# A change to a kernel

A Trainium2 kernel in Tile for eight cores. Each change is traced through the code before it is run; then its result is given, and at the end why.

## The inputs

From the reference program:

~~~python
kernel_name = 'mk_metaformer_d1_conv_nchw96_r2_35d614'
~~~

The reference program's inputs, by name, type and shape, before any split over the cores:

~~~text
x: bfloat16 [4, 48, 128, 128]
L0_conv_w_pc: bfloat16 [12, 12, 3, 3]
L0_conv_w_in: bfloat16 [254, 48, 1, 1]
L0_conv_fft_w: bfloat16 [254, 1, 1, 8, 5]
L0_conv_w_out: bfloat16 [48, 127, 1, 1]
L0_ffn_W1: bfloat16 [192, 48]
L0_ffn_b1: bfloat16 [192]
L0_ffn_W2: bfloat16 [48, 192]
L0_ffn_b2: bfloat16 [48]
~~~

## The kernel

This version passes the check below.

~~~python
import numpy as np
import concourse.bass as bass
from concourse import mybir
from concourse.libnrt import PhysicalAddress, logical_to_physical_core_id
from concourse.replica_groups import get_dma_mask_from_physical
ACT = mybir.ActivationFunctionType
ALU = mybir.AluOpType
AX = mybir.AxisListType
F32, F16, BF16, U16 = mybir.dt.float32, mybir.dt.float16, mybir.dt.bfloat16, mybir.dt.uint16
NODE = 128
MAGIC = float(2**31)
GS = 16.0
def input_shard_spec():
    return {"x": (("core_a", "core_b"), None, None, None)}
def _basis():
    n = np.arange(8)
    B, idx, seen = [], [], set()
    for k1 in range(8):
        for k2 in range(8):
            if (k1, k2) in seen:
                continue
            m = ((-k1) % 8, (-k2) % 8)
            seen |= {(k1, k2), m}
            ph = 2 * np.pi * (k1 * n[:, None] + k2 * n[None, :]) / 8
            kk = (k1, k2) if k2 <= 4 else m
            c, s = np.cos(ph).ravel(), np.sin(ph).ravel()
            B.append(c / np.linalg.norm(c))
            idx.append(kk)
            if m != (k1, k2):
                B.append(s / np.linalg.norm(s))
                idx.append(kk)
    return np.array(B), idx
def _constants():
    B, idx = _basis()
    F = np.zeros((8, 2, 8, 2, 64))
    for p in range(2):
        F[:, p, :, p, :] = B.T.reshape(8, 8, 64)
    F = F.reshape(128, 128)
    G = F.T * GS
    sel = np.zeros((128, 128))
    for f, (a, b) in enumerate(idx):
        for p in range(2):
            if b in (0, 4):
                sel[a * 5 + b, p * 64 + f] += 0.5 / GS
                sel[((-a) % 8) * 5 + b, p * 64 + f] += 0.5 / GS
            else:
                sel[a * 5 + b, p * 64 + f] += 1.0 / GS
    C = 48 * np.eye(48) - 1
    Cm = np.zeros((128, 96))
    Cm[0:48, 0:48] = C
    Cm[64:112, 48:96] = C
    msk = np.zeros((128, 8))
    ex = np.zeros((128, 128))
    for e in range(2):
        for k in range(48):
            msk[e * 64 + k, e * 4 + k // 12] = 1
            ex[k % 12, e * 64 + k] = 1
    return np.concatenate([Cm, np.eye(128), ex, msk, F, G, sel], axis=1).astype(np.float16)
def kernel(tc, ins, outs):
    nc = tc.nc
    x, out = ins["x"], outs[0]
    V, S, P, T = nc.vector, nc.scalar, nc.gpsimd, nc.tensor
    cdata = _constants()
    cdram = nc.inline_tensor(cdata, name="kconst")
    mk = np.zeros((2, 128, 2), np.float32)
    mk[1, 112:, 0] = 1.0
    mk[0, :16, 1] = 1.0
    mdram = nc.inline_tensor(mk, name="kmask")
    zdram = nc.inline_tensor(np.zeros((16, 2048), np.float32), name="kzero")
    with (
        tc.sbuf_pool(name="persist", bufs=1) as pp,
        tc.sbuf_pool(name="work", bufs=2) as wp,
        tc.psum_pool(name="ps", bufs=1) as ps,
    ):
        def bank(tag="m"):
            return ps.tile([128, 512], F32, name=tag, tag=tag, bufs={"z": 2, "ab": 3, "d": 1, "m": 2}[tag])
        def after(later, earlier):
            tc.add_manual_dep(later.ins, earlier.ins.name,
                              mybir.DependencyInfo(mybir.DependencyClass.NoSync, mybir.DependencyReason.DATA),
                              reason="accumulation groups of one bank in turn")
        pid = nc.sync.partition_id()
        half = nc.sync.snap(pid % 2)
        xr = pp.tile([128, 4, 8, 8, 16], BF16, name="xr")
        xs = pp.tile([128, 4, 8, 8, 16], BF16, name="xs")
        xh = pp.tile([48, 8, 8, 16], BF16, name="xh")
        masks = pp.tile([128, 2], F32, name="masks")
        cs = pp.tile([128, cdata.shape[1]], F16, name="cs")
        V.memset(xh[:], 0.0)
        NC1 = 96 + 128 + 128 + 8
        nc.scalar.dma_start(out=cs[:, 0:NC1], in_=cdram[:, 0:NC1])
        for p in (48, 112):
            nc.scalar.dma_start(out=xr[p:p + 16].rearrange("p q r w c -> p (q r w c)").bitcast(F32), in_=zdram[:, :])
        xv = x[0, :, bass.ds(half * 64, 64), :].rearrange("c (q s r) w -> c q s (r w)", q=4, s=2)
        for q0, q1 in ((0, 1), (1, 2), (2, 4)):
            for s in range(2):
                nc.sync.dma_start(out=xr[s * 64:s * 64 + 48, q0:q1].rearrange("p q r w c -> p q (r w c)"),
                                  in_=xv[:, q0:q1, s])
        for r in (0, 7):
            nc.sync.dma_start(out=xh[:, :, r, :],
                              in_=x[0, :, bass.ds(64 - half, 1), :].rearrange("c r (w k) -> c (r w) k", k=16))
        nc.sync.dma_start(out=masks[:], in_=mdram[bass.ds(half, 1), :, :].rearrange("o p k -> (o p) k"))
        Cm, I, Ex, Msk = cs[:, 0:96], cs[:, 96:224], cs[:, 224:352], cs[:, 352:360]
        Fm, Gm, Sel = cs[:, 360:488], cs[:, 488:616], cs[:, 616:744]
        wi = pp.tile([128, 2, 48], BF16, name="wi")
        fw = pp.tile([128, 2, 40], BF16, name="fw")
        wo = pp.tile([48, 128], BF16, name="wo")
        w1a = pp.tile([128, 48], BF16, name="w1a")
        w1c = pp.tile([64, 48], BF16, name="w1c")
        w2 = pp.tile([48, 192], BF16, name="w2")
        wpc = pp.tile([12, 12, 9], BF16, name="wpc")
        b1r = pp.tile([1, 192], BF16, name="b1r")
        b2r = pp.tile([1, 48], BF16, name="b2r")
        P.memset(wo[:, 96:128], 0.0)
        w_in, fft, w_out = ins["L0_conv_w_in"], ins["L0_conv_fft_w"], ins["L0_conv_w_out"]
        W1, b1, W2, b2 = ins["L0_ffn_W1"], ins["L0_ffn_b1"], ins["L0_ffn_W2"], ins["L0_ffn_b2"]
        w_in2 = w_in[:, :, :, :].rearrange("o c a b -> o (c a b)")
        fft2 = fft[:, :, :, :, :].rearrange("o a b r c -> o (a b r c)")
        nc.scalar.dma_start(out=wpc[:], in_=ins["L0_conv_w_pc"][:, :, :, :].rearrange("o i a b -> o i (a b)"))
        nc.scalar.dma_start(out=cs[:, NC1:], in_=cdram[:, NC1:])
        for h in range(2):
            nc.gpsimd.dma_start(out=wi[:, h, :], in_=w_in2[126 * h:126 * h + 128, :])
            nc.gpsimd.dma_start(out=fw[:, h, :], in_=fft2[126 * h:126 * h + 128, :])
        nc.scalar.dma_start(out=wo[:, 0:127], in_=w_out[:, :, :, :].rearrange("o c a b -> o (c a b)"))
        nc.scalar.dma_start(out=w1a[:], in_=W1[0:128, :])
        nc.scalar.dma_start(out=w1c[:], in_=W1[128:192, :])
        nc.scalar.dma_start(out=w2[:], in_=W2[:, :])
        nc.scalar.dma_start(out=b1r[:], in_=b1[:].rearrange("(o p) -> o p", o=1))
        nc.scalar.dma_start(out=b2r[:], in_=b2[:].rearrange("(o p) -> o p", o=1))
        def quant(dst, src):
            V.tensor_scalar(out=dst.bitcast(U16), in0=src.bitcast(U16), scalar1=MAGIC, scalar2=MAGIC,
                            op0=ALU.add, op1=ALU.subtract)
        xt = pp.tile([128, 4, 8, 2, 64], F16, name="xt")
        xt12 = pp.tile([128, 960], F16, name="xt12")
        P.memset(xt[:, :, :, :, 48:64], 0.0)
        x12 = xt12[:].rearrange("p (w g c) -> p w g c", w=8, g=10)
        ss = pp.tile([128, 80], F32, name="ss1")
        rst = pp.tile([128, 80], F32, name="rst1")
        neghalf = pp.tile([128, 16], F32, name="neghalf")
        eps1 = pp.tile([128, 1], F32, name="eps1")
        dummy = pp.tile([128, 2], F32, name="dummy")
        V.memset(eps1[:], 2304.0e-6)
        V.memset(neghalf[:], -0.5)
        S.activation(out=dummy[:, 0:1], in_=eps1[:], func=ACT.Sqrt)
        def rstd1(k):
            S.activation(out=rst[:, k], in_=ss[:, k], func=ACT.Sqrt, bias=eps1[:], scale=1.0 / 48)
            V.reciprocal(out=rst[:, k], in_=rst[:, k])
        def ln1(q):
            V.tensor_copy(out=xs[:, q].rearrange("p w r c -> p r w c"), in_=xr[:, q])
            dps = []
            for w0 in (0, 4):
                dp = bank()
                dps.append(dp)
                for j in range(4):
                    T.matmul(dp[:, j * 96:(j + 1) * 96], lhsT=xs[:, q, w0 + j].rearrange("p r c -> p (r c)"), rhs=Cm,
                             start=True, stop=True)
                k0 = q * 16 + w0 * 2
                sq = wp.tile([128, 384], F32, name="sq", bufs=4)
                S.activation(out=sq[:], in_=dp[:, 0:384], func=ACT.Square)
                V.tensor_reduce(out=ss[:, k0:k0 + 8], in_=sq[:].rearrange("p (k c) -> p k c", c=48), axis=AX.X, op=ALU.add)
            rstd1(slice(q * 16, q * 16 + 16))
            for w0, dp in zip((0, 4), dps):
                k0 = q * 16 + w0 * 2
                d4 = dp[:, 0:384].rearrange("p (w s c) -> p w s c", w=4, s=2)
                r4 = rst[:, k0:k0 + 8].rearrange("p (w s) -> p w s", s=2).unsqueeze(3)
                V.tensor_tensor(out=x12[:, w0:w0 + 4, 1 + 2 * q:3 + 2 * q, :], in0=d4[:, :, :, 0:12],
                                in1=r4.to_broadcast([128, 4, 2, 12]), op=ALU.mult)
                V.tensor_tensor(out=xt[:, q, w0:w0 + 4, :, 12:48], in0=d4[:, :, :, 12:48],
                                in1=r4.to_broadcast([128, 4, 2, 36]), op=ALU.mult)
        def ln1_halo():
            xhp = bank()
            for w in range(8):
                T.matmul(xhp[:, w * 48:(w + 1) * 48], lhsT=xh[:, w].rearrange("p r c -> p (r c)"), rhs=Cm[0:48, 0:48],
                         start=True, stop=True)
            sq = wp.tile([128, 384], F32, name="sq", bufs=4)
            S.activation(out=sq[:], in_=xhp[:, 0:384], func=ACT.Square)
            V.tensor_reduce(out=ss[:, 64:72], in_=sq[:].rearrange("p (w c) -> p w c", w=8), axis=AX.X, op=ALU.add)
            rstd1(slice(64, 72))
            for e in range(2):
                rm = pp.tile([128, 8], F32, name=f"rm{e}")
                V.tensor_scalar(out=rm[:], in0=rst[:, 64:72], scalar1=masks[:, e:e + 1], scalar2=None, op0=ALU.mult)
                V.tensor_tensor(out=x12[:, :, 9 * e, :],
                                in0=xhp[:, 0:384].rearrange("p (w c) -> p w c", w=8)[:, :, 0:12],
                                in1=rm[:].unsqueeze(2).to_broadcast([128, 8, 12]), op=ALU.mult)
        wblk = pp.tile([128, 9, 2, 64], F16, name="wblk")
        P.memset(wblk[:], 0.0)
        w12 = pp.tile([12, 9, 12], F16, name="w12")
        def conv_weights():
            wa = bank()
            for t in range(9):
                T.matmul(wa[0:12, t * 12:(t + 1) * 12], lhsT=wpc[:, :, t], rhs=I[0:12, 0:12], start=True, stop=True)
            V.tensor_copy(out=w12[:].rearrange("p t o -> p (t o)"), in_=wa[0:12, 0:108])
            wb = bank()
            T.matmul(wb[:, 0:108], lhsT=Ex[0:12, :], rhs=w12[:].rearrange("p t o -> p (t o)"), start=True, stop=True)
            for e in range(2):
                V.tensor_tensor(
                    out=wblk[:, :, e, 0:48].rearrange("p t (g o) -> p t g o", g=4),
                    in0=wb[:, 0:108].rearrange("p (t o) -> p t o", o=12).unsqueeze(2).to_broadcast([128, 9, 4, 12]),
                    in1=Msk[:, e * 4:e * 4 + 4].unsqueeze(1).unsqueeze(3).to_broadcast([128, 9, 4, 12]), op=ALU.mult)
        XPs, cvs = [], []
        for h in range(2):
            XPs.append(pp.tile([128, 6, 130], F16, name=f"XP{h}"))
            cvs.append(pp.tile([128, 8, 64], F16, name=f"cv{h}"))
            P.memset(XPs[h][:], 0.0)
        def conv(h):
            XP, cv = XPs[h], cvs[h]
            for w0 in (0, 4):
                tp = bank()
                prev = None
                for j in range(4):
                    b = (w0 + j) * 120 + (1 + 4 * h) * 12
                    for e in range(2):
                        rows = slice(e * 64, e * 64 + 48)
                        c0 = j * 96
                        own = (16, 96, 0, 80) if e == 0 else (0, 80, 48, 128)
                        halo = (0, 16, -12, 112, 128) if e == 0 else (80, 96, 12, 0, 16)
                        m = T.matmul(tp[rows, c0 + own[0]:c0 + own[1]], lhsT=xt12[:, b:b + 48],
                                     rhs=I[:, own[2]:own[3]], start=True, stop=True)
                        T.matmul(tp[rows, c0 + halo[0]:c0 + halo[1]], lhsT=xt12[:, b + halo[2]:b + halo[2] + 48],
                                 rhs=I[:, halo[3]:halo[4]], start=True, stop=True)
                for e in range(2):
                    rows = slice(e * 64, e * 64 + 48)
                    S.copy(out=XP[rows, :, 1 + w0 * 16:65 + w0 * 16].rearrange("p r (w c) -> p w r c", c=16),
                           in_=tp[rows, 0:384].rearrange("p (w r c) -> p w r c", w=4, r=6))
            cp = bank()
            for t in range(9):
                dy, dx = t // 3, t % 3
                T.matmul(cp[:], lhsT=wblk[:, t].rearrange("p e c -> p (e c)"),
                         rhs=XP[:, dy:dy + 4, dx:dx + 128], start=t == 0, stop=t == 8)
            S.copy(out=cv[:].rearrange("p w (r c) -> p r w c", r=4),
                   in_=cp[:].rearrange("p (r w c) -> p r w c", r=4, w=8))
            tb = bank()
            for w in range(8):
                for e in range(2):
                    T.matmul(tb[e * 64:e * 64 + 64, w * 48:w * 48 + 48], lhsT=cv[:, w], rhs=I[:, e * 64:e * 64 + 48],
                             start=True, stop=True)
            for k in range(2):
                S.copy(out=xt[:, 2 * h + k, :, :, 0:12],
                       in_=tb[:, 0:384].rearrange("p (w k s c) -> p k w s c", w=8, k=2, s=2)[:, k])
        WinT = pp.tile([128, 2, 2, 128], F16, name="WinT")
        fwT = pp.tile([40, 2, 128], F16, name="fwT")
        Wf = pp.tile([128, 256], F32, name="Wf")
        woT = pp.tile([128, 2, 128], F16, name="woT")
        cwT = pp.tile([128, 48], F16, name="cwT")
        w1r = pp.tile([128, 3, 128], F16, name="w1r")
        W1T = pp.tile([128, 3, 128], F16, name="W1T")
        w2r = pp.tile([128, 3, 128], F16, name="w2r")
        W2T = pp.tile([128, 3, 128], F16, name="W2T")
        bq = pp.tile([128, 3], F32, name="bq")
        b16 = pp.tile([128, 3], F16, name="b16")
        for t in (WinT, woT, w1r, w2r, fwT, b16):
            P.memset(t[:], 0.0)
        def weights_a():
            wps = bank()
            for d in range(2):
                r = slice(d * 64, d * 64 + 48)
                for h in range(2):
                    T.matmul(wps[r, h * 128:h * 128 + 127], lhsT=wi[:, h, :], rhs=I[:, h:h + 127], start=True, stop=True)
                V.tensor_copy(out=WinT[r, d, :, 0:127],
                              in_=wps[r, 0:256].rearrange("p (h c) -> p h c", h=2)[:, :, 0:127])
            fps = bank()
            for h in range(2):
                T.matmul(fps[0:40, h * 128:h * 128 + 127], lhsT=fw[:, h, :], rhs=I[:, h:h + 127], start=True, stop=True)
            V.tensor_copy(out=fwT[:, :, 0:127], in_=fps[0:40, 0:256].rearrange("p (h c) -> p h c", h=2)[:, :, 0:127])
            fps2 = bank()
            T.matmul(fps2[:, 0:256], lhsT=Sel[0:40, :], rhs=fwT[:].rearrange("p h c -> p (h c)"), start=True, stop=True)
            V.tensor_copy(out=Wf[:], in_=fps2[:, 0:256])
        def weights_b():
            wps = bank()
            T.matmul(wps[:, 0:48], lhsT=wo[:, :], rhs=I[0:48, 0:48], start=True, stop=True)
            T.matmul(wps[:, 64:112], lhsT=wo[:, :], rhs=Cm[0:48, 0:48], start=True, stop=True)
            S.mul(out=woT[:, 0, 0:48], in_=wps[:, 0:48], mul=GS)
            S.mul(out=woT[:, 1, 64:112], in_=wps[:, 0:48], mul=GS)
            S.mul(out=cwT[:], in_=wps[:, 64:112], mul=GS)
            w1p, w2p, bp = bank(), bank(), bank()
            T.matmul(w2p[:, 0:48], lhsT=w2[:, 0:128], rhs=I[0:48, 0:48], start=True, stop=True)
            T.matmul(bp[:, 0:1], lhsT=b1r[:, 0:128], rhs=I[0:1, 0:1], start=True, stop=True)
            for d in range(2):
                r, rf = slice(d * 64, d * 64 + 48), slice(d * 64, d * 64 + 64)
                T.matmul(w1p[r, 0:128], lhsT=w1a[:], rhs=I, start=True, stop=True)
                T.matmul(w1p[r, 128:192], lhsT=w1c[:], rhs=I[0:64, 0:64], start=True, stop=True)
                S.copy(out=w1r[r, d, :], in_=w1p[r, 0:128])
                S.copy(out=w1r[r, 2, d * 64:d * 64 + 64], in_=w1p[r, 128:192])
                T.matmul(w2p[rf, 64:112], lhsT=w2[:, 128:192], rhs=I[0:48, 0:48], start=True, stop=True)
                S.copy(out=w2r[:, d, d * 64:d * 64 + 48], in_=w2p[:, 0:48])
                S.copy(out=w2r[rf, 2, d * 64:d * 64 + 48], in_=w2p[rf, 64:112])
                T.matmul(bp[rf, 1:2], lhsT=b1r[:, 128:192], rhs=I[0:1, 0:1], start=True, stop=True)
                T.matmul(bp[r, 2:3], lhsT=b2r[:, :], rhs=I[0:1, 0:1], start=True, stop=True)
                S.copy(out=b16[r, 2:3], in_=bp[r, 2:3])
            S.copy(out=b16[:, 0:2], in_=bp[:, 0:2])
            quant(W1T[:], w1r[:])
            quant(W2T[:], w2r[:])
            quant(b16[:], b16[:])
            V.tensor_copy(out=bq[:], in_=b16[:])
        tqs = []
        for k in range(3):
            tqs.append(pp.tile([128, 4, 2, 64], F16, name=f"tq{k}"))
            P.memset(tqs[k][:, :, :, 48:64], 0.0)
        XF, zf, g, dps, rs2, tT, h16, hq, yb, obs = {}, {}, {}, {}, {}, {}, {}, {}, {}, {}
        xsf = xs[:].rearrange("p q w r c -> p (q w) (r c)")
        xtf = xt[:].rearrange("p q w s c -> p (q w) (s c)")
        def dft(u):
            fp = bank()
            for j in range(4):
                T.matmul(fp[:, j * 128:(j + 1) * 128], lhsT=xtf[:, u * 4 + j], rhs=Fm, start=True, stop=True)
            XF[u] = wp.tile([128, 4, 128], F16, name="XF")
            S.copy(out=XF[u][:].rearrange("p w f -> p (w f)"), in_=fp[:])
            zf[u] = wp.tile([128, 4, 2, 256], F16, name="zf")
            g[u] = wp.tile([128, 2, 4, 128], F16, name="g", bufs=4)
        def spec(u, j):
            zp = bank("z")
            T.matmul(zp[:], lhsT=XF[u][:, j, :], rhs=WinT[:].rearrange("p s h c -> p (s h c)"), start=True, stop=True)
            V.tensor_tensor(out=zf[u][:, j], in0=zp[:].rearrange("p (s c) -> p s c", s=2),
                            in1=Wf[:].unsqueeze(1).to_broadcast([128, 2, 256]), op=ALU.mult)
        def gate(u, s):
            ap_, bp_ = bank("ab"), bank("ab")
            for k, t in ((0, ap_), (1, bp_)):
                for j in range(4):
                    T.matmul(t[:, j * 128:(j + 1) * 128], lhsT=zf[u][:, j, s, k * 128:k * 128 + 128], rhs=Gm,
                             start=True, stop=True)
            ga = wp.tile([128, 512], F16, name="ga")
            S.activation(out=ga[:], in_=ap_[:], func=ACT.Gelu)
            V.scalar_tensor_tensor(out=g[u][:, s].rearrange("p w k -> p (w k)"), in0=bp_[:],
                                   scalar=1.0 / GS, in1=ga[:], op0=ALU.mult, op1=ALU.mult)
        def ln2_stats(u):
            dp = dps[u] = bank("d")
            prev = None
            for j in range(4):
                for s in range(2):
                    c0 = j * 96 + s * 48
                    m0 = T.matmul(dp[:, c0:c0 + 48], lhsT=xsf[:, u * 4 + j], rhs=Cm[:, s * 48:s * 48 + 48],
                                  start=True, stop=False)
                    m1 = T.matmul(dp[:, c0:c0 + 48], lhsT=g[u][:, s, j], rhs=cwT[:], start=False, stop=True)
                    if prev is not None:
                        after(m0, prev)
                    prev = m1
            sq2 = wp.tile([128, 384], F32, name="sq2")
            ss2 = wp.tile([128, 8], F32, name="ss2")
            rs2[u] = wp.tile([128, 8], F32, name="rs2")
            S.activation(out=sq2[:], in_=dp[:, 0:384], func=ACT.Square)
            V.tensor_reduce(out=ss2[:], in_=sq2[:].rearrange("p (k c) -> p k c", c=48), axis=AX.X, op=ALU.add)
            P.tensor_scalar(out=rs2[u][:], in0=ss2[:], scalar1=1.0 / 48, scalar2=2304.0e-5, op0=ALU.mult, op1=ALU.add)
            P.tensor_tensor(out=rs2[u][:], in0=rs2[u][:], in1=neghalf[:, 0:8], op=ALU.pow)
        def ln2_norm(u):
            tn = wp.tile([128, 4, 2, 48], F16, name="tn")
            V.tensor_tensor(out=tn[:], in0=dps[u][:, 0:384].rearrange("p (w s c) -> p w s c", w=4, s=2),
                            in1=rs2[u][:].rearrange("p (w s) -> p w s", s=2).unsqueeze(3).to_broadcast([128, 4, 2, 48]),
                            op=ALU.mult)
            quant(tqs[u % 3][:, :, :, 0:48], tn[:])
        def ffn_in(u):
            tp = bank()
            for j in range(4):
                T.matmul(tp[:, j * 128:(j + 1) * 128], lhsT=tqs[u % 3][:, j].rearrange("p s c -> p (s c)"), rhs=I,
                         start=True, stop=True)
            tT[u] = wp.tile([128, 512], F16, name="tT")
            S.copy(out=tT[u][:], in_=tp[:])
            h16[u] = wp.tile([128, 3, 512], F16, name="h16")
            hq[u] = wp.tile([128, 3, 512], F16, name="hq")
        def ffn_h(u, m):
            hps = bank()
            T.matmul(hps[:], lhsT=W1T[:, m], rhs=tT[u][:], start=True, stop=True)
            S.copy(out=h16[u][:, m], in_=hps[:])
        def relu(u, m):
            k, c = (slice(0, 2), 0) if m == 0 else (slice(2, 3), 1)
            V.tensor_scalar(out=h16[u][:, k], in0=h16[u][:, k], scalar1=bq[:, c:c + 1], scalar2=0.0, op0=ALU.add, op1=ALU.max)
            if m:
                quant(hq[u][:], h16[u][:])
        def ffn_out(u):
            yp = bank()
            for m in range(3):
                T.matmul(yp[:], lhsT=W2T[:, m], rhs=hq[u][:, m], start=m == 0, stop=m == 2)
            y16 = wp.tile([128, 512], F16, name="y16")
            S.copy(out=y16[:], in_=yp[:])
            yb[u] = wp.tile([128, 512], F16, name="yb")
            V.tensor_scalar(out=yb[u][:], in0=y16[:], scalar1=bq[:, 2:3], scalar2=None, op0=ALU.add)
        def result(u):
            q, w0 = u // 2, u % 2 * 4
            if u % 2 == 0:
                obs[q] = wp.tile([128, 8, 8, 16], BF16, name="ob")
            xp2 = bank()
            for s in range(2):
                T.matmul(xp2[:], lhsT=woT[:, s], rhs=g[u][:, s].rearrange("p w k -> p (w k)"), start=s == 0, stop=False)
            T.matmul(xp2[:], lhsT=I, rhs=xs[:, q, w0:w0 + 4].rearrange("p w r c -> p (w r c)"), start=False, stop=True)
            V.tensor_tensor(out=obs[q][:, :, w0:w0 + 4, :].rearrange("p r w c -> p w r c"),
                            in0=xp2[:].rearrange("p (w r c) -> p w r c", w=4, r=8),
                            in1=yb[u][:].rearrange("p (w r c) -> p w r c", w=4, r=8), op=ALU.add)
        def step(t):
            u, v, w = t, t - 1, t - 2
            U, VV, W = 0 <= u < 8, 0 <= v < 8, 0 <= w < 8
            if U:
                spec(u, 0)
            if W:
                ln2_norm(w)
            if U:
                spec(u, 1)
            if VV:
                gate(v, 0)
            if W:
                ffn_in(w)
            if U:
                spec(u, 2)
            if VV:
                gate(v, 1)
            if W:
                ffn_h(w, 0)
                ffn_h(w, 1)
            if U:
                spec(u, 3)
            if W:
                relu(w, 0)
                ffn_h(w, 2)
                relu(w, 1)
            if 0 <= u + 1 < 8:
                dft(u + 1)
            if VV:
                ln2_stats(v)
            if W:
                ffn_out(w)
                result(w)
        recv = pp.tile([128, 8, 4, 1024], BF16, name="recv")
        ov = out[:, :, :, :].rearrange("b c (h q s r) w -> q s c b h (r w)", h=2, q=4, s=2)
        def send(cc, q, ob):
            obf = ob[:].rearrange("p r w c -> p (r w c)")
            for arm in tc.SwitchCoreId([mybir.EngineType.Pool, mybir.EngineType.SP], n=NODE):
                me = arm.logical % 8
                root = logical_to_physical_core_id(arm.logical - me, arm.node_id_4, trn_type="TRN2")
                if me == 0:
                    n = sum(
                        get_dma_mask_from_physical(
                            logical_to_physical_core_id(arm.logical + r, arm.node_id_4, trn_type="TRN2"), root
                        ).bit_count() for r in range(1, 8))
                    for s in range(2):
                        nc.sync.dma_start(out=ov[q, s, :, 0, 0], in_=obf[s * 64:s * 64 + 48])
                    if q == 0:
                        cc.wait_entry_barrier(synchronizes=[recv[:]])
                    cc.wait_inc(cc.sems[q], n, acquire=[recv[:]])
                    for s in range(2):
                        r = slice(s * 64, s * 64 + 48)
                        nc.sync.dma_start(out=ov[q, s, :, :, 1], in_=recv[r, 1:8:2, q])
                        nc.sync.dma_start(out=ov[q, s, :, 1:4, 0], in_=recv[r, 2:8:2, q])
                else:
                    pa = PhysicalAddress.from_phys(root, node_id=arm.node_id_4)
                    cc.remote_dma(recv[:, me, q, :], obf,
                                  remote_sem=cc.sems[q], pid=pa.pnc, routing_id=pa.rid,
                                  dma_engine_mask=get_dma_mask_from_physical(int(arm) % 128, root))
        with tc.collective(replica_groups=[list(range(8))], shared_outs=[recv[:]], sems=4) as cc:
            conv_weights()
            ln1(0)
            ln1(1)
            ln1_halo()
            ln1(2)
            conv(0)
            ln1(3)
            S.activation(out=dummy[:, 1:2], in_=rst[:, 63:64], func=ACT.Gelu)
            weights_a()
            weights_b()
            ENG = {mybir.EngineType.PE, mybir.EngineType.Activation, mybir.EngineType.DVE}
            with tc.manual_schedule(engines=ENG):
                dft(0)
                conv(1)
                for q in range(4):
                    for t in ((0, 1, 2, 3), (4, 5), (6, 7), (8, 9))[q]:
                        step(t)
                    send(cc, q, obs[q])
~~~

## The check

Each version is built for the chip and then run in the instruction-level simulator with its race detector on. The run must end, and the outputs must be finite and agree with the reference within bounds. A version can fail by a data race, a semaphore race, a deadlock, NaN or inf, wrong values, a read of memory that it has not written, or a refusal by the build. The simulator fills memory that was never written with NaN and refuses most reads of bytes that still belong to an earlier tile. Tile gives a tile its slot at its first write; tiles of one tag take their slots in the order in which the code first writes them, while other ready work may be reordered; a deadlock over slots is found when the kernel is built.

## Change 1, to the kernel above

~~~diff
--- before.py
+++ after.py
@@ -87,18 +87,21 @@
         cs = pp.tile([128, cdata.shape[1]], F16, name="cs")
         V.memset(xh[:], 0.0)
         NC1 = 96 + 128 + 128 + 8
+        wpc = pp.tile([12, 12, 9], BF16, name="wpc")
         nc.scalar.dma_start(out=cs[:, 0:NC1], in_=cdram[:, 0:NC1])
+        nc.scalar.dma_start(out=wpc[:], in_=ins["L0_conv_w_pc"][:, :, :, :].rearrange("o i a b -> o i (a b)"))
         for p in (48, 112):
             nc.scalar.dma_start(out=xr[p:p + 16].rearrange("p q r w c -> p (q r w c)").bitcast(F32), in_=zdram[:, :])
         xv = x[0, :, bass.ds(half * 64, 64), :].rearrange("c (q s r) w -> c q s (r w)", q=4, s=2)
-        for q0, q1 in ((0, 1), (1, 2), (2, 4)):
+        for q0, q1 in ((0, 1), (1, 2), (2, 3), (3, 4)):
             for s in range(2):
                 nc.sync.dma_start(out=xr[s * 64:s * 64 + 48, q0:q1].rearrange("p q r w c -> p q (r w c)"),
                                   in_=xv[:, q0:q1, s])
-        for r in (0, 7):
-            nc.sync.dma_start(out=xh[:, :, r, :],
-                              in_=x[0, :, bass.ds(64 - half, 1), :].rearrange("c r (w k) -> c (r w) k", k=16))
-        nc.sync.dma_start(out=masks[:], in_=mdram[bass.ds(half, 1), :, :].rearrange("o p k -> (o p) k"))
+            if q0 == 1:
+                for r in (0, 7):
+                    nc.sync.dma_start(out=xh[:, :, r, :],
+                                      in_=x[0, :, bass.ds(64 - half, 1), :].rearrange("c r (w k) -> c (r w) k", k=16))
+                nc.sync.dma_start(out=masks[:], in_=mdram[bass.ds(half, 1), :, :].rearrange("o p k -> (o p) k"))
         Cm, I, Ex, Msk = cs[:, 0:96], cs[:, 96:224], cs[:, 224:352], cs[:, 352:360]
         Fm, Gm, Sel = cs[:, 360:488], cs[:, 488:616], cs[:, 616:744]
         wi = pp.tile([128, 2, 48], BF16, name="wi")
@@ -107,7 +110,6 @@
         w1a = pp.tile([128, 48], BF16, name="w1a")
         w1c = pp.tile([64, 48], BF16, name="w1c")
         w2 = pp.tile([48, 192], BF16, name="w2")
-        wpc = pp.tile([12, 12, 9], BF16, name="wpc")
         b1r = pp.tile([1, 192], BF16, name="b1r")
         b2r = pp.tile([1, 48], BF16, name="b2r")
         P.memset(wo[:, 96:128], 0.0)
@@ -115,24 +117,24 @@
         W1, b1, W2, b2 = ins["L0_ffn_W1"], ins["L0_ffn_b1"], ins["L0_ffn_W2"], ins["L0_ffn_b2"]
         w_in2 = w_in[:, :, :, :].rearrange("o c a b -> o (c a b)")
         fft2 = fft[:, :, :, :, :].rearrange("o a b r c -> o (a b r c)")
-        nc.scalar.dma_start(out=wpc[:], in_=ins["L0_conv_w_pc"][:, :, :, :].rearrange("o i a b -> o i (a b)"))
-        nc.scalar.dma_start(out=cs[:, NC1:], in_=cdram[:, NC1:])
+        nc.sync.dma_start(out=cs[:, NC1:], in_=cdram[:, NC1:])
         for h in range(2):
             nc.gpsimd.dma_start(out=wi[:, h, :], in_=w_in2[126 * h:126 * h + 128, :])
             nc.gpsimd.dma_start(out=fw[:, h, :], in_=fft2[126 * h:126 * h + 128, :])
-        nc.scalar.dma_start(out=wo[:, 0:127], in_=w_out[:, :, :, :].rearrange("o c a b -> o (c a b)"))
-        nc.scalar.dma_start(out=w1a[:], in_=W1[0:128, :])
-        nc.scalar.dma_start(out=w1c[:], in_=W1[128:192, :])
-        nc.scalar.dma_start(out=w2[:], in_=W2[:, :])
-        nc.scalar.dma_start(out=b1r[:], in_=b1[:].rearrange("(o p) -> o p", o=1))
-        nc.scalar.dma_start(out=b2r[:], in_=b2[:].rearrange("(o p) -> o p", o=1))
+        nc.sync.dma_start(out=wo[:, 0:127], in_=w_out[:, :, :, :].rearrange("o c a b -> o (c a b)"))
+        nc.sync.dma_start(out=w1a[:], in_=W1[0:128, :])
+        nc.sync.dma_start(out=w1c[:], in_=W1[128:192, :])
+        nc.sync.dma_start(out=w2[:], in_=W2[:, :])
+        nc.sync.dma_start(out=b1r[:], in_=b1[:].rearrange("(o p) -> o p", o=1))
+        nc.sync.dma_start(out=b2r[:], in_=b2[:].rearrange("(o p) -> o p", o=1))
         def quant(dst, src):
             V.tensor_scalar(out=dst.bitcast(U16), in0=src.bitcast(U16), scalar1=MAGIC, scalar2=MAGIC,
                             op0=ALU.add, op1=ALU.subtract)
         xt = pp.tile([128, 4, 8, 2, 64], F16, name="xt")
-        xt12 = pp.tile([128, 960], F16, name="xt12")
+        xt12 = pp.tile([128, 976], F16, name="xt12")
         P.memset(xt[:, :, :, :, 48:64], 0.0)
-        x12 = xt12[:].rearrange("p (w g c) -> p w g c", w=8, g=10)
+        P.memset(xt12[:, 960:976], 0.0)
+        x12 = xt12[:, 0:960].rearrange("p (w g c) -> p w g c", w=8, g=10)
         ss = pp.tile([128, 80], F32, name="ss1")
         rst = pp.tile([128, 80], F32, name="rst1")
         neghalf = pp.tile([128, 16], F32, name="neghalf")
@@ -144,12 +146,11 @@
         def rstd1(k):
             S.activation(out=rst[:, k], in_=ss[:, k], func=ACT.Sqrt, bias=eps1[:], scale=1.0 / 48)
             V.reciprocal(out=rst[:, k], in_=rst[:, k])
-        def ln1(q):
-            V.tensor_copy(out=xs[:, q].rearrange("p w r c -> p r w c"), in_=xr[:, q])
-            dps = []
-            for w0 in (0, 4):
-                dp = bank()
-                dps.append(dp)
+        dp1 = {}
+        def ln1_stats(q, tags):
+            (V.tensor_copy if q < 2 else P.tensor_copy)(out=xs[:, q].rearrange("p w r c -> p r w c"), in_=xr[:, q])
+            dp1[q] = [bank(t) for t in tags]
+            for w0, dp in zip((0, 4), dp1[q]):
                 for j in range(4):
                     T.matmul(dp[:, j * 96:(j + 1) * 96], lhsT=xs[:, q, w0 + j].rearrange("p r c -> p (r c)"), rhs=Cm,
                              start=True, stop=True)
@@ -158,16 +159,17 @@
                 S.activation(out=sq[:], in_=dp[:, 0:384], func=ACT.Square)
                 V.tensor_reduce(out=ss[:, k0:k0 + 8], in_=sq[:].rearrange("p (k c) -> p k c", c=48), axis=AX.X, op=ALU.add)
             rstd1(slice(q * 16, q * 16 + 16))
-            for w0, dp in zip((0, 4), dps):
-                k0 = q * 16 + w0 * 2
-                d4 = dp[:, 0:384].rearrange("p (w s c) -> p w s c", w=4, s=2)
-                r4 = rst[:, k0:k0 + 8].rearrange("p (w s) -> p w s", s=2).unsqueeze(3)
-                V.tensor_tensor(out=x12[:, w0:w0 + 4, 1 + 2 * q:3 + 2 * q, :], in0=d4[:, :, :, 0:12],
-                                in1=r4.to_broadcast([128, 4, 2, 12]), op=ALU.mult)
-                V.tensor_tensor(out=xt[:, q, w0:w0 + 4, :, 12:48], in0=d4[:, :, :, 12:48],
-                                in1=r4.to_broadcast([128, 4, 2, 36]), op=ALU.mult)
+        def ln1_norm(q):
+            d4 = [dp[:, 0:384].rearrange("p (w s c) -> p w s c", w=4, s=2) for dp in dp1[q]]
+            r4 = [rst[:, q * 16 + k * 8:q * 16 + k * 8 + 8].rearrange("p (w s) -> p w s", s=2).unsqueeze(3) for k in range(2)]
+            for k in range(2):
+                V.tensor_tensor(out=x12[:, k * 4:k * 4 + 4, 1 + 2 * q:3 + 2 * q, :], in0=d4[k][:, :, :, 0:12],
+                                in1=r4[k].to_broadcast([128, 4, 2, 12]), op=ALU.mult)
+            for k in range(2):
+                V.tensor_tensor(out=xt[:, q, k * 4:k * 4 + 4, :, 12:48], in0=d4[k][:, :, :, 12:48],
+                                in1=r4[k].to_broadcast([128, 4, 2, 36]), op=ALU.mult)
         def ln1_halo():
-            xhp = bank()
+            xhp = bank("d")
             for w in range(8):
                 T.matmul(xhp[:, w * 48:(w + 1) * 48], lhsT=xh[:, w].rearrange("p r c -> p (r c)"), rhs=Cm[0:48, 0:48],
                          start=True, stop=True)
@@ -182,7 +184,7 @@
                                 in0=xhp[:, 0:384].rearrange("p (w c) -> p w c", w=8)[:, :, 0:12],
                                 in1=rm[:].unsqueeze(2).to_broadcast([128, 8, 12]), op=ALU.mult)
         wblk = pp.tile([128, 9, 2, 64], F16, name="wblk")
-        P.memset(wblk[:], 0.0)
+        P.memset(wblk[:, :, :, 48:64], 0.0)
         w12 = pp.tile([12, 9, 12], F16, name="w12")
         def conv_weights():
             wa = bank()
@@ -200,38 +202,37 @@
         for h in range(2):
             XPs.append(pp.tile([128, 6, 130], F16, name=f"XP{h}"))
             cvs.append(pp.tile([128, 8, 64], F16, name=f"cv{h}"))
-            P.memset(XPs[h][:], 0.0)
-        def conv(h):
-            XP, cv = XPs[h], cvs[h]
+            P.memset(XPs[h][:, :, 0:130:129], 0.0)
+        def conv_in(h):
+            XP = XPs[h]
             for w0 in (0, 4):
                 tp = bank()
-                prev = None
                 for j in range(4):
                     b = (w0 + j) * 120 + (1 + 4 * h) * 12
                     for e in range(2):
-                        rows = slice(e * 64, e * 64 + 48)
+                        rows = slice(e * 64, e * 64 + 64)
                         c0 = j * 96
                         own = (16, 96, 0, 80) if e == 0 else (0, 80, 48, 128)
                         halo = (0, 16, -12, 112, 128) if e == 0 else (80, 96, 12, 0, 16)
-                        m = T.matmul(tp[rows, c0 + own[0]:c0 + own[1]], lhsT=xt12[:, b:b + 48],
-                                     rhs=I[:, own[2]:own[3]], start=True, stop=True)
-                        T.matmul(tp[rows, c0 + halo[0]:c0 + halo[1]], lhsT=xt12[:, b + halo[2]:b + halo[2] + 48],
+                        T.matmul(tp[rows, c0 + own[0]:c0 + own[1]], lhsT=xt12[:, b:b + 64],
+                                 rhs=I[:, own[2]:own[3]], start=True, stop=True)
+                        T.matmul(tp[rows, c0 + halo[0]:c0 + halo[1]], lhsT=xt12[:, b + halo[2]:b + halo[2] + 64],
                                  rhs=I[:, halo[3]:halo[4]], start=True, stop=True)
-                for e in range(2):
-                    rows = slice(e * 64, e * 64 + 48)
-                    S.copy(out=XP[rows, :, 1 + w0 * 16:65 + w0 * 16].rearrange("p r (w c) -> p w r c", c=16),
-                           in_=tp[rows, 0:384].rearrange("p (w r c) -> p w r c", w=4, r=6))
-            cp = bank()
+                S.copy(out=XP[:, :, 1 + w0 * 16:65 + w0 * 16].rearrange("p r (w c) -> p w r c", c=16),
+                       in_=tp[:, 0:384].rearrange("p (w r c) -> p w r c", w=4, r=6))
+        def conv_taps(h, tag):
+            cp = bank(tag)
             for t in range(9):
                 dy, dx = t // 3, t % 3
                 T.matmul(cp[:], lhsT=wblk[:, t].rearrange("p e c -> p (e c)"),
-                         rhs=XP[:, dy:dy + 4, dx:dx + 128], start=t == 0, stop=t == 8)
-            S.copy(out=cv[:].rearrange("p w (r c) -> p r w c", r=4),
+                         rhs=XPs[h][:, dy:dy + 4, dx:dx + 128], start=t == 0, stop=t == 8)
+            S.copy(out=cvs[h][:].rearrange("p w (r c) -> p r w c", r=4),
                    in_=cp[:].rearrange("p (r w c) -> p r w c", r=4, w=8))
+        def conv_back(h):
             tb = bank()
             for w in range(8):
                 for e in range(2):
-                    T.matmul(tb[e * 64:e * 64 + 64, w * 48:w * 48 + 48], lhsT=cv[:, w], rhs=I[:, e * 64:e * 64 + 48],
+                    T.matmul(tb[e * 64:e * 64 + 64, w * 48:w * 48 + 48], lhsT=cvs[h][:, w], rhs=I[:, e * 64:e * 64 + 48],
                              start=True, stop=True)
             for k in range(2):
                 S.copy(out=xt[:, 2 * h + k, :, :, 0:12],
@@ -309,8 +310,13 @@
         def spec(u, j):
             zp = bank("z")
             T.matmul(zp[:], lhsT=XF[u][:, j, :], rhs=WinT[:].rearrange("p s h c -> p (s h c)"), start=True, stop=True)
-            V.tensor_tensor(out=zf[u][:, j], in0=zp[:].rearrange("p (s c) -> p s c", s=2),
-                            in1=Wf[:].unsqueeze(1).to_broadcast([128, 2, 256]), op=ALU.mult)
+            if j % 2 == 0:
+                V.tensor_tensor(out=zf[u][:, j], in0=zp[:].rearrange("p (s c) -> p s c", s=2),
+                                in1=Wf[:].unsqueeze(1).to_broadcast([128, 2, 256]), op=ALU.mult)
+            else:
+                zc = wp.tile([128, 2, 256], F16, name="zc", bufs=4)
+                S.copy(out=zc[:].rearrange("p s c -> p (s c)"), in_=zp[:])
+                P.tensor_tensor(out=zf[u][:, j], in0=zc[:], in1=Wf[:].unsqueeze(1).to_broadcast([128, 2, 256]), op=ALU.mult)
         def gate(u, s):
             ap_, bp_ = bank("ab"), bank("ab")
             for k, t in ((0, ap_), (1, bp_)):
@@ -337,7 +343,13 @@
             ss2 = wp.tile([128, 8], F32, name="ss2")
             rs2[u] = wp.tile([128, 8], F32, name="rs2")
             S.activation(out=sq2[:], in_=dp[:, 0:384], func=ACT.Square)
-            V.tensor_reduce(out=ss2[:], in_=sq2[:].rearrange("p (k c) -> p k c", c=48), axis=AX.X, op=ALU.add)
+            s3 = sq2[:].rearrange("p (k c) -> p k c", c=48)
+            n = 24
+            while n >= 3:
+                P.tensor_tensor(out=s3[:, :, 0:n], in0=s3[:, :, 0:n], in1=s3[:, :, n:2 * n], op=ALU.add)
+                n //= 2
+            P.tensor_tensor(out=s3[:, :, 0], in0=s3[:, :, 0], in1=s3[:, :, 1], op=ALU.add)
+            P.tensor_tensor(out=ss2[:], in0=s3[:, :, 0], in1=s3[:, :, 2], op=ALU.add)
             P.tensor_scalar(out=rs2[u][:], in0=ss2[:], scalar1=1.0 / 48, scalar2=2304.0e-5, op0=ALU.mult, op1=ALU.add)
             P.tensor_tensor(out=rs2[u][:], in0=rs2[u][:], in1=neghalf[:, 0:8], op=ALU.pow)
         def ln2_norm(u):
@@ -443,21 +455,31 @@
                                   remote_sem=cc.sems[q], pid=pa.pnc, routing_id=pa.rid,
                                   dma_engine_mask=get_dma_mask_from_physical(int(arm) % 128, root))
         with tc.collective(replica_groups=[list(range(8))], shared_outs=[recv[:]], sems=4) as cc:
-            conv_weights()
-            ln1(0)
-            ln1(1)
-            ln1_halo()
-            ln1(2)
-            conv(0)
-            ln1(3)
-            S.activation(out=dummy[:, 1:2], in_=rst[:, 63:64], func=ACT.Gelu)
-            weights_a()
-            weights_b()
             ENG = {mybir.EngineType.PE, mybir.EngineType.Activation, mybir.EngineType.DVE}
             with tc.manual_schedule(engines=ENG):
+                conv_weights()
+                ln1_stats(0, ("ab", "ab"))
+                ln1_stats(1, ("z", "z"))
+                ln1_norm(0)
+                ln1_stats(2, ("ab", "m"))
+                ln1_norm(1)
+                ln1_halo()
+                ln1_norm(2)
+                conv_in(0)
+                ln1_stats(3, ("z", "z"))
+                S.activation(out=dummy[:, 1:2], in_=rst[:, 63:64], func=ACT.Gelu)
+                weights_a()
+                weights_b()
+                conv_taps(0, "ab")
+                ln1_norm(3)
+                conv_back(0)
                 dft(0)
-                conv(1)
                 for q in range(4):
                     for t in ((0, 1, 2, 3), (4, 5), (6, 7), (8, 9))[q]:
+                        if t == 1:
+                            conv_in(1)
+                            conv_taps(1, "ab")
                         step(t)
+                        if t == 1:
+                            conv_back(1)
                     send(cc, q, obs[q])
~~~

### Trace

1. The hunks in order.
   - Loads: `wpc` and its DMA move up. `xr` is loaded as four q pieces. The `xh` and `masks` DMAs sit after q0 == 1. The `cs[:, NC1:]`, `wo`, `w1a`, `w1c`, `w2`, `b1r` and `b2r` DMAs go to the sync queue.
   - `xt12`: grows from 960 to 976 columns, with a memset of 960:976. `x12` is the first 960.
   - `ln1`: split into `ln1_stats(q, tags)` and `ln1_norm(q)`. Bank tags are passed in, and q >= 2 copies on GpSimd.
   - `ln1_halo`: bank tag "d".
   - `wblk` and `XP`: memsets narrowed.
   - `conv`: split into `conv_in`, `conv_taps` and `conv_back`. lhsT becomes 64 wide, and one 128-row copy goes to `XP`.
   - `spec`: odd j goes through `zc` on ScalarE, then GpSimd.
   - `ln2_stats`: reduction tree on GpSimd.
   - Driver: the whole prologue, including `weights_a` and `weights_b`, moves inside `tc.manual_schedule(engines=ENG)` for PE, Activation and DVE.

2. Loads. q pieces (0,1), (1,2), (2,3), (3,4) with s = 0, 1 cover the same bytes as before. `zdram` still fills partitions 48:64 and 112:128. `wpc` is allocated before its DMA, and `cs[:, NC1:]` is still written once before `Sel`, `Fm` and `Gm` are read. Changing queues matters only if an order relied on the queue, and each reader depends on the tile's own write. Closed.

3. `wblk`. The memset covers 48:64. Does anything leave 0:48 unwritten? `conv_weights` writes `wblk[:, :, e, 0:48]` for e = 0, 1 over all 128 partitions and 9 taps. `Ex` and `Msk` are zero at partitions 48:64 and 112:128, so the product there is 0. Covered.

4. `XP`. The memset writes columns 0 and 129 (step 129). The copies write columns 1:65 (w0 = 0) and 65:129 (w0 = 4) on all 128 partitions and 6 rows. In `tp`, each j has own columns 16:96 plus halo 0:16 for e = 0, and own 0:80 plus halo 80:96 for e = 1. With M = 64, partitions 0:64 and 64:128 are fully written, so `tp` has no hole.

5. The wider lhsT reads 16 more columns of `xt12`. Are they written? In each w, group g occupies columns 12g to 12g+11. Groups 1+2q and 2+2q come from `ln1_norm(q)`; 0 and 9 come from `ln1_halo`.
   - h = 1, w = 7, halo +12: b = 840 + 60 = 900, range 912:976. The tail 960:976 is memset.
   - h = 0, w = 0, own: 12:76, groups 1 to 6. Halo -12: 0:64, groups 0 to 5.
   - h = 0, w = 0, halo +12: 24:88. Columns 84:88 are in group 7, which belongs to q = 3.
   - h = 0, w = 7, halo +12: 864:928. Columns 924:928 are again group 7.

   In the driver `conv_in(0)` follows `ln1_norm(2)`, and `ln1_norm(3)` comes only after `conv_taps(0, "ab")`. Those columns have no writer before the read. In a run, those never-written columns would be read for `tp` rows 124 to 127, which go on to `XP`. The zero weights there do not help, since the columns are read all the same. This is a definite run-time fault, if a run is reached.

6. Pool slots under the fixed order. Bank counts are z 2, ab 3, d 1, m 2.
   - `conv_weights`: `wa` and `wb` on m, each read and done.
   - `ln1_stats(0)`: two ab. `ln1_stats(1)`: two z. `ln1_norm(0)` ends the two ab.
   - `ln1_stats(2)`: third ab and one m. m's slot is free after `wa`.
   - `ln1_norm(1)` ends z; the halo uses d; `ln1_norm(2)` ends ab and m.
   - `conv_in(0)`: two m in turn, each ended by its ScalarE copy. `ln1_stats(3)`: two z, held until `ln1_norm(3)`; no z is asked for between.

   No cycle up to here.

7. `weights_a` in order: `wps`, `fps` and `fps2` on m, each finished by a DVE copy before a third is needed. Two slots suffice.

8. `weights_b`, unchanged text but now with PE order fixed. The order of first writes on m is `wps`, `w2p`, `bp`, `w1p`.
   - `wps` is written, then read by three `S.mul`, and ends.
   - `T.matmul(w2p[:, 0:48], ...)` takes one slot.
   - `T.matmul(bp[:, 0:1], ...)` takes the other, after `wps` ends.
   - At d = 0, `T.matmul(w1p[r, 0:128], lhsT=w1a[:], rhs=I, ...)` is the first write of `w1p` and needs a third slot.

   Can `w2p` or `bp` end first? `w2p` is still to be written by `T.matmul(w2p[rf, 64:112], ...)` at d = 0 and d = 1, then read by `S.copy`. `bp` is still to be written at `bp[rf, 1:2]` and `bp[r, 2:3]`, and read by `S.copy(out=b16[:, 0:2], in_=bp[:, 0:2])` after the loop. All of those matmuls stand behind the `w1p` matmul on PE.

9. Why did the former driver get through with the same three tiles and two slots? There `weights_b()` stood before the `with tc.manual_schedule` line. The first writes kept their tag order, but the remaining `w2p` and `bp` matmuls of both d, and the copies between them, need nothing of `w1p`, so as ready work they could pass the blocked `w1p` matmul. Their copies then release a slot. With PE held to the written order, that escape is gone: `w1p` waits for `w2p` or `bp` to be released, and each release waits for a matmul queued after `w1p`. This cycle is over slots, so the build meets it.

10. Remaining places.
    - `spec`: `zc` is SBUF, written by ScalarE from PSUM; GpSimd touches only SBUF `zc`, `Wf` and `zf`, which respects the Trainium skill's PSUM page, where GpSimd has no PSUM access.
    - Reduction tree: n = 24, 12, 6, 3 halves 48 to 3 columns, then 0+1 and +2 gives the full sum. In place, the output range 0:n is the first input's own range, disjoint from n:2n.
    - `conv_taps(1, "ab")` before `step(1)`: it follows `step(0)`, which has no gate, so ab is free.
    - `conv_back(1)` comes after `step(1)`, whose `dft(2)` reads `xt` u = 2, that is q = 1, written by `conv_back(0)`. `dft(4)` is in `step(3)`, after `conv_back(1)`. In order.

11. Two faults stand. The unwritten group 7 columns would need a run to show. The m-tag cycle in `weights_b` is met at build, on the fixed PE order, and so should come first. The forecast is a deadlock over PSUM slots; the remaining doubt is how strictly `manual_schedule` holds PE to the written order, and were it looser, the unwritten read of step 5 would follow.

Verdict before the run: it deadlocks (chance of passing: 3 in 100).

### Result

The version deadlocked.

~~~text
concourse.bass_interp.DeadlockException: Deadlock detected!
Tile m_377 (needed by I-382, InstMatmult from kernel.py::280) is waiting for a slot of tag 'm' (without tag= or offset=, a tile's tag is its name) of pool 'ps' (bufs=2); all of that tag's slots are held by m_378, m_379.
If the tiles on a line above must be live at the same time, raise bufs= for their tag or give some of them another tag.
Core 0, ins I-383, InstMatmult from kernel.py::281 deadlocked waiting for instruction I-382, InstMatmult from kernel.py::280 to start in instruction I-383
Core 0, ins I-384, InstTensorCopy from kernel.py::282 deadlocked waiting for instruction I-383, InstMatmult from kernel.py::281 to complete in instruction I-384
Core 0, ins I-384, InstTensorCopy from kernel.py::282 deadlocked waiting for instruction I-382, InstMatmult from kernel.py::280 to complete in instruction I-384
Core 0, ins I-385, InstTensorCopy from kernel.py::283 deadlocked waiting for instruction I-383, InstMatmult from kernel.py::281 to complete in instruction I-385
Core 0, ins I-385, InstTensorCopy from kernel.py::283 deadlocked waiting for instruction I-384, InstTensorCopy from kernel.py::282 to start in instruction I-385
Core 0, ins I-386, InstMatmult from kernel.py::284 deadlocked waiting for instruction I-383, InstMatmult from kernel.py::281 to start in instruction I-386
Core 0, ins I-387, InstTensorCopy from kernel.py::285 deadlocked waiting for instruction I-386, InstMatmult from kernel.py::284 to complete in instruction I-387
Core 0, ins I-387, InstTensorCopy from kernel.py::285 deadlocked waiting for instruction I-385, InstTensorCopy from kernel.py::283 to start in instruction I-387
Core 0, ins I-388, InstTensorCopy from kernel.py::286 deadlocked waiting for instruction I-386, InstMatmult from kernel.py::284 to complete in instruction I-388
Core 0, ins I-388, InstTensorCopy from kernel.py::286 deadlocked waiting for instruction I-387, InstTensorCopy fr
~~~

## Trying a fix

Step 8 found this cycle: m_377 is `w1p`, needed by I-382 at line 280, while m_378 (`w2p`) and m_379 (`bp`) hold both `m` slots. The message is cut at I-388. `bp` needs a slot from another tag; step 5's unwritten group 7 columns need an initial value.

~~~diff
--- before.py
+++ after.py
@@ -134,5 +134,5 @@
         xt12 = pp.tile([128, 976], F16, name="xt12")
         P.memset(xt[:, :, :, :, 48:64], 0.0)
-        P.memset(xt12[:, 960:976], 0.0)
+        P.memset(xt12[:], 0.0)
         x12 = xt12[:, 0:960].rearrange("p (w g c) -> p w g c", w=8, g=10)
         ss = pp.tile([128, 80], F32, name="ss1")
@@ -273,5 +273,5 @@
             S.mul(out=woT[:, 1, 64:112], in_=wps[:, 0:48], mul=GS)
             S.mul(out=cwT[:], in_=wps[:, 64:112], mul=GS)
-            w1p, w2p, bp = bank(), bank(), bank()
+            w1p, w2p, bp = bank(), bank(), bank("ab")
             T.matmul(w2p[:, 0:48], lhsT=w2[:, 0:128], rhs=I[0:48, 0:48], start=True, stop=True)
             T.matmul(bp[:, 0:1], lhsT=b1r[:, 0:128], rhs=I[0:1, 0:1], start=True, stop=True)
~~~

At `weights_b` all three `ab` slots are released, so `bp` starts at once; `w1p` then waits only for the earlier `wps`, whose three `S.mul` reads precede it. `conv_taps(0, "ab")` still finds a slot. The full memset makes columns 84:88 of each window zero, and they reach only zero-weight rows. PSUM banks stay at eight. Remaining doubt: the rounding through `zc`, the GpSimd operands with mixed dtypes, or a hidden fault later in the run. Chance of passing: 80 in 100.

The patched version passed the check.

The run confirms that both patched lines pass the check together; no run tested either alone, and the patched version was not run on a chip. The patch cures the deadlock and the unwritten read and keeps the whole change. It adds an order that the change did not have: every `ln1_norm` and `ln1_halo` write to `xt12` now waits for the full GpSimd memset. The wide read of step 5 needs only the first four columns of group 7 cleared, besides the tail.

## Why change 1 failed

The rule, stated under the check, is that a tile takes its slot at its first write: `w1p` is named first in `bank(), bank(), bank()`, yet it is the tile that waits. Before the change `weights_b()` stood outside `tc.manual_schedule`, where ready matmuls could pass the blocked one. The second rule: a column that a matmul reads needs an earlier writer even when its result meets only zero weights, since a read of memory not written is itself a failure in the check.

On a chip. The build stops while the instructions are being ordered, so no program exists and nothing reaches a chip.

The trace in hindsight. The forecast was right. Step 8 decided it, by following the first writes `wps`, `w2p`, `bp`, `w1p` against two slots. Step 9 rested on a reading of how strictly `manual_schedule` holds PE; the message supports it, since I-386, a matmul into `w2p`, waits for I-383, an earlier PE instruction that writes `w1p`, to start.

Step 5's second fault holds on the code: at h = 0, w = 0 the halo read 24:88 takes columns 84:88 of group 7, which only the later `ln1_norm(3)` writes. No run reached it, as the failing version stopped at build. The patched version does not have it, because `P.memset(xt12[:], 0.0)` writes the whole tile first.

To carry over. When code with several live tiles of one tag is moved under a manual schedule, walk first writes in the fixed engine order and count slots: at least one holder's release must not depend on work that is held behind the waiting write. Recheck also that reads made wider, ahead of a later producer, still have a writer for every column.
